# Reordered pipeline tail of the layer-norm stages on Pool, Activation and Vector, with the last tile's scaling on Vector

A Trainium2 kernel in raw Bass, reviewed for correctness before it was run.

## The reference

~~~python
import numpy as np
import jax
import jax.numpy as jnp
def _softmax(x, axis=-1):
    return jax.nn.softmax(x, axis=axis)
def _gelu(x):
    return jax.nn.gelu(x, approximate=True)
def _silu(x):
    return jax.nn.silu(x)
def _sigmoid(x):
    return jax.nn.sigmoid(x)
def _layernorm(x, axis=-1, eps=1e-05):
    m = jnp.mean(x, axis=axis, keepdims=True)
    v = jnp.var(x, axis=axis, keepdims=True)
    return (x - m) / jnp.sqrt(v + eps)
def _scatter_add(tgt, idx, src, axis=0):
    return tgt.at[idx].add(src)
def _segment_sum(src, seg, n):
    return jax.ops.segment_sum(src, seg, n)
kernel_name = 'mk_cond_seq_d1_seqx_r4_557c2a'
def setup_inputs(seed: int=0):
    np.random.seed(seed)
    _w = jnp.asarray
    def _rec_inputs():
        import jax
        import jax.numpy as jnp
        _rk = jax.random.key(seed)
        x = -1.528e-05 + 0.9999 * jax.random.normal(jax.random.fold_in(_rk, 1), (64, 64, 512), jnp.float32)
        _lenS = 64 - jax.random.randint(jax.random.fold_in(_rk, 7), (64,), 0, max(1, 64 // 4) + 1, jnp.int32)
        _lenS2 = 64 - jax.random.randint(jax.random.fold_in(_rk, 8), (64,), 0, max(1, 64 // 4) + 1, jnp.int32)
        itok_B_1_2 = jax.random.randint(jax.random.fold_in(_rk, 11), (64,), 1, 3, jnp.int32)
        return (x, itok_B_1_2)
    x, itok_B_1_2 = _rec_inputs()
    def _L0_cond_setup():
        import jax, jax.numpy as jnp
        import numpy as np
        B, S, H = (8, 512, 512)
        BN = 256
        E = 3
        LN_EPS = 1e-05
        key = jax.random.key(seed)
        ks = jax.random.split(key, 8)
        stream = jax.random.randint(ks[0], (B,), 0, E, dtype=jnp.int32)
        hidden_states = jax.random.normal(ks[1], (B, S, H), dtype=jnp.float32)
        W_down = jax.random.normal(ks[2], (E, H, BN), dtype=jnp.float32) * 0.02
        b_down = jnp.zeros((E, BN), dtype=jnp.float32)
        W_up = jax.random.normal(ks[3], (E, BN, H), dtype=jnp.float32) * 0.02
        b_up = jnp.zeros((E, H), dtype=jnp.float32)
        ln_w = jnp.ones((E, H), dtype=jnp.float32)
        ln_b = jnp.zeros((E, H), dtype=jnp.float32)
        return {'stream': stream, 'hidden_states': hidden_states, 'W_down': W_down, 'b_down': b_down, 'W_up': W_up, 'b_up': b_up, 'ln_w': ln_w, 'ln_b': ln_b}
    _L0_cond_all = _L0_cond_setup()
    _L0_cond_in = {k: v for k, v in _L0_cond_all.items() if k in ('W_down', 'b_down', 'W_up', 'b_up', 'ln_w', 'ln_b')}
    del _L0_cond_all
    return {'x': x, 'itok_B_1_2': itok_B_1_2, 'L0_cond_W_down': _L0_cond_in['W_down'], 'L0_cond_b_down': _L0_cond_in['b_down'], 'L0_cond_W_up': _L0_cond_in['W_up'], 'L0_cond_b_up': _L0_cond_in['b_up'], 'L0_cond_ln_w': _L0_cond_in['ln_w'], 'L0_cond_ln_b': _L0_cond_in['ln_b']}
def reference(x, itok_B_1_2, L0_cond_W_down, L0_cond_b_down, L0_cond_W_up, L0_cond_b_up, L0_cond_ln_w, L0_cond_ln_b):
    import jax
    import jax.numpy as jnp
    def _L0_cond_ref(stream, hidden_states, W_down, b_down, W_up, b_up, ln_w, ln_b):
        import jax, jax.numpy as jnp
        import numpy as np
        B, S, H = (8, 512, 512)
        BN = 256
        E = 3
        LN_EPS = 1e-05
        Wd = W_down[stream]
        bd = b_down[stream]
        Wu = W_up[stream]
        bu = b_up[stream]
        g = ln_w[stream]
        b = ln_b[stream]
        residual = hidden_states
        h = jnp.einsum('bsh,bhk->bsk', hidden_states, Wd) + bd[:, None, :]
        h = jax.nn.gelu(h, approximate=False)
        h = jnp.einsum('bsk,bkh->bsh', h, Wu) + bu[:, None, :]
        h = residual + h
        mean = jnp.mean(h, axis=-1, keepdims=True)
        var = jnp.mean(jnp.square(h - mean), axis=-1, keepdims=True)
        h = (h - mean) * jax.lax.rsqrt(var + LN_EPS)
        return h * g[:, None, :] + b[:, None, :]
    x = _L0_cond_ref(itok_B_1_2, x, L0_cond_W_down, L0_cond_b_down, L0_cond_W_up, L0_cond_b_up, L0_cond_ln_w, L0_cond_ln_b)
    return x
_drawn_inputs = setup_inputs
def setup_inputs(seed=0):
    import zlib
    import numpy as np
    out = dict(_drawn_inputs(seed))
    spreads = {'L0_cond_b_down': (0.0, 0.413),
     'L0_cond_b_up': (0.0, 0.1),
     'L0_cond_ln_w': (1.0, 0.2),
     'L0_cond_ln_b': (0.0, 0.1)}
    factors = {}
    for name, (base, spread) in spreads.items():
        noise = np.random.default_rng([zlib.crc32(name.encode()), seed]).standard_normal(out[name].shape)
        drawn = base * np.exp(spread * noise) if base else spread * noise
        out[name] = jnp.asarray(drawn.astype(out[name].dtype))
    for name, factor in factors.items():
        out[name] = (out[name] * factor).astype(out[name].dtype)
    return out
~~~

## The kernel before

This version passed the check below.

~~~python
from contextlib import ExitStack
import concourse.bass as bass
from concourse import mybir
F32 = mybir.dt.float32
F32R = mybir.dt.float32r
I32 = mybir.dt.int32
ALU = mybir.AluOpType
ACT = mybir.ActivationFunctionType
P = 128
LN_EPS = 1e-5
def adapter_program(nc, x, itok, w_down, b_down, w_up, b_up, ln_w, ln_b, out):
    B, S, H = x.shape
    E, _, BN = w_down.shape
    assert 2 * S == P and H % P == 0 and BN % P == 0 and B & (B - 1) == 0
    KH = H // P
    KB = BN // P
    TILES = (B + E - 1) // 2
    SLOTS = 2 * TILES
    CODE = E * B
    RANGE = 256
    TO_EVEN = 1.5 * 2 ** 24
    E_MASK = RANGE // B - 1
    assert CODE <= RANGE and RANGE * SLOTS < 2 ** 24
    DEEP = 4
    FAR = 8
    STORE_A_LAG = 13
    STORE_LAG = 6
    WARM_UPS = 11
    W2 = 6
    PAR = 2
    with ExitStack() as ctx:
        def sb(name, shape, dt=F32):
            return ctx.enter_context(nc.sbuf_tensor(name, shape, dt))
        def ps(name, shape, dt=F32):
            return ctx.enter_context(nc.psum_tensor(name, shape, dt))
        def sem(name):
            return ctx.enter_context(nc.semaphore(name))
        ident = sb("ident", [P, P])
        ones_r = sb("ones_r", [2, P], F32R)
        half_neg = sb("half_neg", [P, 1])
        act_warm = sb("act_warm", [P, 1])
        before = sb("before", [B, B])
        slot_row = sb("slot_row", [B, SLOTS])
        batch_col = sb("batch_col", [B, 1])
        is_row1 = sb("is_row1", [2, 1])
        sign_row = sb("sign_row", [2, 1])
        wd = sb("wd", [P, E, KH, BN])
        wd_hi = sb("wd_hi", [P, E * KH * BN], F32R)
        wd_lo = sb("wd_lo", [P, E * KH * BN], F32R)
        wu = sb("wu", [P, E, KB, H])
        wu_hi = sb("wu_hi", [P, E * KB * H], F32R)
        wu_lo = sb("wu_lo", [P, E * KB * H], F32R)
        bd = sb("bd", [2, E * BN])
        bd_hi = sb("bd_hi", [2, E * BN], F32R)
        bd_rest = sb("bd_rest", [2, E * BN])
        bd_parts = sb("bd_parts", [2, E * BN], F32R)
        bu_rows = sb("bu_rows", [P, E * H])
        lnw_rows = sb("lnw_rows", [P, E * H])
        lnb_rows = sb("lnb_rows", [P, E * H])
        itok_all_i = sb("itok_all_i", [B, B], I32)
        itok_all = sb("itok_all", [B, B])
        itok_own = sb("itok_own", [B, 1])
        sort_a = sb("sort_a", [B, B])
        sort_c = sb("sort_c", [B, B])
        sort_b = sb("sort_b", [B, E, B])
        rank = sb("rank", [B, 1])
        count = sb("count", [B, E - 1])
        even_off = sb("even_off", [B, E - 1])
        behind = sb("behind", [B, E - 1])
        sort_d = sb("sort_d", [B, E - 1])
        ahead = sb("ahead", [B, 1])
        pos = sb("pos", [B, 1])
        code_col = sb("code_col", [B, 1])
        key_col = sb("key_col", [B, 1])
        onehot = sb("onehot", [B, SLOTS])
        key_filled = sb("key_filled", [1, 1 + SLOTS], I32)
        slot_batch = sb("slot_batch", [1, SLOTS], I32)
        io_table = sb("io_table", [1, 3 * (TILES + STORE_A_LAG)], I32)
        tile_expert = sb("tile_expert", [1, TILES], I32)
        zero_row = sb("zero_row", [1, SLOTS])
        key_f = sb("key_f", [1, 1 + SLOTS])
        slot_same = sb("slot_same", [1, SLOTS])
        slot_batch_f = sb("slot_batch_f", [1, SLOTS])
        slot_store = sb("slot_store", [1, SLOTS], I32)
        xs = sb("xs", [P, FAR, H])
        xb = sb("xb", [P, DEEP, H])
        xT_hi = sb("xT_hi", [P, PAR, KH * P], F32R)
        xT_lo = sb("xT_lo", [P, PAR, KH * P], F32R)
        g = sb("g", [P, PAR, BN])
        gT_hi = sb("gT_hi", [P, PAR, KB * P], F32R)
        gT_lo = sb("gT_lo", [P, PAR, KB * P], F32R)
        r = sb("r", [P, DEEP, H])
        r_sum = sb("r_sum", [P, DEEP])
        r_nmean = sb("r_nmean", [P, DEEP])
        sq_junk = sb("sq_junk", [P, H])
        sq_sum = sb("sq_sum", [P, DEEP])
        var_eps = sb("var_eps", [P, DEEP])
        rstd = sb("rstd", [P, DEEP])
        normed = sb("normed", [P, PAR, H])
        scaled = sb("scaled", [P, PAR, H])
        res = sb("res", [P, FAR, H])
        xT_ps = [ps(f"xT_ps{i}", [P, KH * P]) for i in range(PAR)]
        h_ps = [ps(f"h_ps{i}", [P, 512]) for i in range(PAR)]
        gT_ps = [ps(f"gT_ps{i}", [P, 512]) for i in range(PAR)]
        y_ps = [ps(f"y_ps{i}", [P, H]) for i in range(PAR)]
        key_ps = gT_ps[1]
        itok_in = sem("itok_in")
        wd_in = [sem(f"wd_in{e}") for e in range(E)]
        wu_in = [sem(f"wu_in{e}") for e in range(E)]
        bd_in = sem("bd_in")
        bu_in = sem("bu_in")
        lnw_in = sem("lnw_in")
        lnb_in = sem("lnb_in")
        const_raw = sem("const_raw")
        const_ready = sem("const_ready")
        sorting = sem("sorting")
        key_ready = sem("key_ready")
        slots_ready = sem("slots_ready")
        w_hi_ready = sem("w_hi_ready")
        wd_lo_ready = sem("wd_lo_ready")
        wu_lo_ready = sem("wu_lo_ready")
        bd_step = sem("bd_step")
        x_in = [sem(f"x_in{i}") for i in range(FAR)]
        xT_ready = sem("xT_ready")
        xhi_ready = sem("xhi_ready")
        xlo_ready = sem("xlo_ready")
        h_ready = sem("h_ready")
        g_ready = sem("g_ready")
        gT_ready = sem("gT_ready")
        ghi_ready = sem("ghi_ready")
        glo_ready = sem("glo_ready")
        y_ready = sem("y_ready")
        xb_ready = sem("xb_ready")
        r_ready = sem("r_ready")
        nmean_ready = sem("nmean_ready")
        sq_ready = sem("sq_ready")
        var_ready = sem("var_ready")
        rstd_ready = sem("rstd_ready")
        normed_ready = sem("normed_ready")
        scaled_ready = sem("scaled_ready")
        res_ready = sem("res_ready")
        stored = [sem(f"stored{i}") for i in range(FAR)]
        def ds(start, n):
            return bass.ds(start, n)
        def loaded(eng, table, at, most):
            return nc.values_load(table[0:1, ds(at, 1)], engines=[eng.engine], min_val=0, max_val=most,
                                  skip_runtime_bounds_check_because="the sort clamps the experts, and so all codes")
        def expert_of(eng, t):
            return loaded(eng, tile_expert, t, E - 1)
        def landed_count(t, c):
            return 32 * (t // FAR + 1) if isinstance(t, int) else t * (32 // FAR) + 32 - (32 // FAR) * (c % FAR)
        def tiles(eng, step, first, last, unroll):
            whole = (last + 1 - first) // unroll
            with eng.Fori(0, whole) as k:
                for c in range(unroll):
                    step(k * unroll + (first + c), (first + c) % unroll)
            for t in range(first + whole * unroll, last + 1):
                step(t, t % unroll)
        def load_w_down(eng, e):
            eng.dma_start(wd[:, e, :, :], w_down[e].rearrange("(c p) n -> p c n", p=P)).then_inc(wd_in[e], 16)
        def load_w_up(eng, e):
            eng.dma_start(wu[:, e, :, :], w_up[e].rearrange("(c p) n -> p c n", p=P)).then_inc(wu_in[e], 16)
        def w_down_low(eng, e):
            part = slice(e * KH * BN, (e + 1) * KH * BN)
            return eng.tensor_tensor(wd_lo[:, part], wd[:, e, :, :].rearrange("p c n -> p (c n)"),
                                     wd_hi[:, part].bitcast(F32), ALU.subtract)
        def w_up_low(eng, e):
            part = slice(e * KB * H, (e + 1) * KB * H)
            return eng.tensor_tensor(wu_lo[:, part], wu[:, e, :, :].rearrange("p c n -> p (c n)"),
                                     wu_hi[:, part].bitcast(F32), ALU.subtract)
        block = ctx.enter_context(nc.Block())
        @block.sync
        def _(sp):
            sp.dma_start(itok_all_i[:], itok.rearrange("(a b) -> a b", a=1).broadcast_to([B, B])).then_inc(itok_in, 16)
            for e in range(0, E, 2):
                load_w_down(sp, e)
            sp.wait_ge(slots_ready, 2)
            io_regs = [sp.alloc_register(f"io{i}") for i in range(3)]
            def entries(t, first, n):
                sp.reg_load(io_regs[:n], io_table[0:1, ds(3 * t + first, n)])
                return [sp.snap(reg, min_val=0, max_val=B - 1) for reg in io_regs[:n]]
            def load(t, c, batches):
                if not isinstance(t, int) or t >= FAR:
                    sp.wait_ge(xT_ready, t - FAR + 1)
                    sp.wait_ge(xb_ready, t - FAR + 1)
                for half in range(2):
                    sp.dma_start(xs[half * S:(half + 1) * S, c % FAR, :],
                                 x[ds(batches[half], 1), :, :].rearrange("a s h -> (a s) h")).then_inc(x_in[c % FAR], 16)
            def store(t, c, batch):
                sp.wait_ge(res_ready, t + 1)
                sp.dma_start(out[ds(batch, 1), :, :].rearrange("a s h -> (a s) h"), res[0:S, c % FAR, :],
                             bounds_check="skip_entire_dma").then_inc(stored[c % FAR], 16)
            vectors = {2: (bu_rows, b_up, bu_in), 3: (lnw_rows, ln_w, lnw_in), 4: (lnb_rows, ln_b, lnb_in)}
            for t in range(STORE_A_LAG):
                load(t, t, entries(t, 0, 2))
                if t + 1 < E:
                    load_w_up(sp, t + 1)
                if t in vectors:
                    rows, vec, landed = vectors[t]
                    sp.dma_start(rows[:], vec.rearrange("(a e) h -> a (e h)", a=1).broadcast_to([P, E * H])).then_inc(landed, 16)
            sp.wait_ge(slots_ready, 3)
            def body(t, c):
                batch_a, batch_b, out_a = entries(t, 0, 3)
                load(t, c, (batch_a, batch_b))
                store(t - STORE_A_LAG, c + 2 * FAR - STORE_A_LAG, out_a)
            tiles(sp, body, STORE_A_LAG, TILES - 1, 8)
            for t in range(TILES - STORE_A_LAG, TILES):
                store(t, t, *entries(t + STORE_A_LAG, 2, 1))
            for i in range(FAR):
                sp.wait_ge(stored[i], 32 * len(range(i, TILES, FAR)))
        @block.gpsimd
        def _(pool):
            pool.memset(ident[:], 0.0).then_inc(const_raw, 1)
            pool.memset(before[:], 0.0).then_inc(const_raw, 1)
            pool.memset(half_neg[:], -0.5).then_inc(const_ready, 1)
            pool.iota(slot_row[:], pattern=[[1, SLOTS]], base=0, channel_multiplier=0,
                      allow_small_or_imprecise_dtypes=True).then_inc(const_ready, 1)
            pool.iota(batch_col[:], pattern=[[0, 1]], base=0, channel_multiplier=1,
                      allow_small_or_imprecise_dtypes=True).then_inc(const_ready, 1)
            pool.iota(is_row1[:], pattern=[[0, 1]], base=0, channel_multiplier=1,
                      allow_small_or_imprecise_dtypes=True).then_inc(const_ready, 1)
            pool.iota(sign_row[:], pattern=[[0, 1]], base=1, channel_multiplier=-2,
                      allow_small_or_imprecise_dtypes=True).then_inc(const_ready, 1)
            pool.wait_ge(const_raw, 2)
            pool.affine_select(out=before[:], in_=before[:], compare_op=ALU.is_ge, fill=1.0, base=0,
                               pattern=[[1, B]], channel_multiplier=-1).then_inc(const_ready, 1)
            pool.affine_select(out=ident[:], in_=ident[:], compare_op=ALU.not_equal, fill=1.0, base=0,
                               pattern=[[-1, P]], channel_multiplier=1).then_inc(const_ready, 1)
            for e in range(E - 1):
                pool.wait_ge(w_hi_ready, e + 1)
                w_down_low(pool, e).then_inc(wd_lo_ready, 1)
            pool.wait_ge(slots_ready, 2)
            def add_bias(t, c):
                e = expert_of(pool, t)
                pool.wait_ge(x_in[c % FAR], landed_count(t, c))
                if not isinstance(t, int) or t >= DEEP:
                    pool.wait_ge(r_ready, t - DEEP + 1)
                pool.tensor_tensor(xb[:, c % DEEP, :], xs[:, c % FAR, :], bu_rows[:, ds(e * H, H)],
                                   ALU.add).then_inc(xb_ready, 1)
            def power(t, c):
                pool.wait_ge(var_ready, t + 1)
                pool.tensor_tensor(rstd[:, c % DEEP:c % DEEP + 1], var_eps[:, c % DEEP:c % DEEP + 1], half_neg[:],
                                   ALU.pow).then_inc(rstd_ready, 1)
            def scale(t, c):
                e = expert_of(pool, t)
                pool.wait_ge(normed_ready, t + 1)
                if not isinstance(t, int) or t >= PAR:
                    pool.wait_ge(res_ready, t - PAR + 1)
                pool.tensor_tensor(scaled[:, c % PAR, :], normed[:, c % PAR, :], lnw_rows[:, ds(e * H, H)],
                                   ALU.mult).then_inc(scaled_ready, 1)
            pool.wait_ge(w_hi_ready, E + 2)
            w_up_low(pool, 1).then_inc(wu_lo_ready, 1)
            pool.wait_ge(bu_in, 16)
            for t in range(4):
                add_bias(t, t)
            pool.wait_ge(lnw_in, 16)
            def body(t, c):
                power(t, c)
                add_bias(t + 4, c + 4)
                scale(t, c)
            body(0, 0)
            tiles(pool, body, 1, TILES - 5, 8)
            for t in range(TILES - 4, TILES):
                power(t, t)
                scale(t, t)
        @block.scalar
        def _(act):
            act.dma_start(bd[:], b_down.rearrange("(a e) n -> a (e n)", a=1).broadcast_to([2, E * BN])).then_inc(bd_in, 16)
            for e in range(1, E, 2):
                load_w_down(act, e)
            load_w_up(act, 0)
            act.wait_ge(const_ready, 1)
            act.activation(act_warm[:], half_neg[:], ACT.Gelu)
            def store(t, c):
                batch = nc.values_load(slot_store[0:1, ds(2 * t + 1, 1)], engines=[act.engine], min_val=0, max_val=B - 1,
                                       skip_runtime_bounds_check_because="the DMA checks it: beyond B - 1 it skips")
                act.wait_ge(res_ready, t + 1)
                act.dma_start(out[ds(batch, 1), :, :].rearrange("a s h -> (a s) h"), res[S:P, c % FAR, :],
                              bounds_check="skip_entire_dma").then_inc(stored[c % FAR], 16)
            def x_hi(t, c):
                act.wait_ge(xT_ready, t + 1)
                act.copy(xT_hi[:, c % PAR, :], xT_ps[c % PAR][:]).then_inc(xhi_ready, 1)
            def gelu(t, c):
                act.wait_ge(h_ready, t + 1)
                act.activation(g[:, c % PAR, :], h_ps[c % PAR][:, 0:BN], ACT.Gelu).then_inc(g_ready, 1)
            def g_hi(t, c):
                act.wait_ge(gT_ready, t + 1)
                act.copy(gT_hi[:, c % PAR, :], gT_ps[c % PAR][:, 0:BN]).then_inc(ghi_ready, 1)
            def square(t, c):
                act.wait_ge(nmean_ready, t + 1)
                if not isinstance(t, int) or t >= 1:
                    act.wait_ge(sq_ready, t)
                act.activation(sq_junk[:], r[:, c % DEEP, :], ACT.Square, bias=r_nmean[:, c % DEEP:c % DEEP + 1],
                               accum_out=sq_sum[:, c % DEEP:c % DEEP + 1]).then_inc(sq_ready, 1)
            for e in range(E):
                act.wait_ge(wd_in[e], 16)
                act.copy(wd_hi[:, e * KH * BN:(e + 1) * KH * BN],
                         wd[:, e, :, :].rearrange("p c n -> p (c n)")).then_inc(w_hi_ready, 1)
            def wu_high(e):
                act.wait_ge(wu_in[e], 16)
                act.copy(wu_hi[:, e * KB * H:(e + 1) * KB * H],
                         wu[:, e, :, :].rearrange("p c n -> p (c n)")).then_inc(w_hi_ready, 1)
            wu_high(0)
            x_hi(0, 0)
            wu_high(1)
            x_hi(1, 1)
            wu_high(2)
            gelu(0, 0)
            x_hi(2, 2)
            def body(t, c):
                g_hi(t - 1, c + 7)
                if not isinstance(t, int) or t >= STORE_LAG:
                    store(t - STORE_LAG, c + 2 * FAR - STORE_LAG)
                gelu(t, c)
                x_hi(t + 2, c + 2)
                if not isinstance(t, int) or t >= 2:
                    square(t - 2, c + 6)
            act.wait_ge(slots_ready, 3)
            for t in range(1, STORE_LAG + 2):
                body(t, t)
            tiles(act, body, STORE_LAG + 2, TILES - 3, 8)
            for t in range(TILES - 2, TILES + STORE_LAG):
                if t - 1 < TILES:
                    g_hi(t - 1, t - 1)
                if t < TILES:
                    gelu(t, t)
                if t - 2 < TILES:
                    square(t - 2, t - 2)
                store(t - STORE_LAG, t - STORE_LAG)
        @block.vector
        def _(dve):
            steps = [0]
            def link(ins):
                steps[0] += 1
                ins.then_inc(sorting, 1)
                dve.wait_ge(sorting, steps[0])
            dve.memset(key_filled[0:1, 0:1], -1)
            dve.memset(zero_row[:], 0.0)
            dve.memset(ones_r[:].bitcast(F32), 1.0).then_inc(bd_step, 1)
            dve.wait_ge(const_ready, 7)
            dve.wait_ge(itok_in, 16)
            link(dve.tensor_scalar(itok_all[:], itok_all_i[:], 0.0, float(E - 1), ALU.max, ALU.min))
            link(dve.scalar_tensor_tensor(out=sort_c[:], in0=itok_all[:], scalar=1.0, in1=ident[0:B, 0:B],
                                          op0=ALU.mult, op1=ALU.mult, accum_out=itok_own[:]))
            dve.scalar_tensor_tensor(out=sort_a[:], in0=itok_all[:], scalar=itok_own[:], in1=before[:],
                                     op0=ALU.is_equal, op1=ALU.mult, accum_out=rank[:])
            for e in range(E - 1):
                dve.tensor_scalar(behind[:, e:e + 1], itok_own[:], float(e + 1), None, ALU.is_ge)
            for e in range(E - 1):
                last = dve.tensor_scalar(sort_b[:, e, :], itok_all[:], float(e), None, ALU.is_equal, ALU.add,
                                         accum_out=count[:, e:e + 1])
            link(last)
            link(dve.tensor_scalar(even_off[:], count[:], 0.5, TO_EVEN, ALU.add, ALU.add))
            dve.tensor_scalar(code_col[:], itok_own[:], float(B), batch_col[:], ALU.mult, ALU.add)
            link(dve.scalar_tensor_tensor(out=sort_d[:], in0=even_off[:], scalar=-TO_EVEN, in1=behind[:],
                                          op0=ALU.add, op1=ALU.mult, accum_out=ahead[:]))
            link(dve.tensor_tensor(pos[:], rank[:], ahead[:], ALU.add))
            dve.tensor_scalar(key_col[:], pos[:], float(RANGE), code_col[:], ALU.mult, ALU.add)
            dve.tensor_scalar(onehot[:], slot_row[:], pos[:], None, ALU.is_equal).then_inc(key_ready, 1)
            dve.wait_ge(key_ready, 2)
            link(dve.tensor_tensor_scan(key_filled[:, 1:1 + SLOTS], key_ps[0:1, 0:SLOTS], zero_row[:], 0.0, ALU.max, ALU.max))
            io_view = io_table[:].rearrange("p (t n) -> p t n", n=3)
            dve.tensor_scalar(io_view[:, 0:TILES, 0:2], key_filled[:, 1:1 + SLOTS].rearrange("p (t n) -> p t n", n=2),
                              B - 1, None, ALU.bitwise_and).then_inc(slots_ready, 1)
            dve.tensor_scalar(tile_expert[:], key_filled[:, 1:1 + SLOTS:2], B.bit_length() - 1, E_MASK,
                              ALU.logical_shift_right, ALU.bitwise_and).then_inc(slots_ready, 1)
            dve.tensor_copy(key_f[:], key_filled[:])
            link(dve.tensor_scalar(slot_batch[:], key_filled[:, 1:1 + SLOTS], B - 1, None, ALU.bitwise_and))
            link(dve.tensor_copy(slot_batch_f[:], slot_batch[:]))
            link(dve.tensor_tensor(slot_same[:], key_f[:, 1:1 + SLOTS], key_f[:, 0:SLOTS], ALU.is_equal))
            link(dve.scalar_tensor_tensor(out=slot_store[:], in0=slot_same[:], scalar=float(B), in1=slot_batch_f[:],
                                     op0=ALU.mult, op1=ALU.add))
            dve.tensor_copy(io_view[:, STORE_A_LAG:, 2], slot_store[:, 0:SLOTS:2]).then_inc(slots_ready, 1)
            dve.wait_ge(bd_in, 16)
            dve.tensor_copy(bd_hi[:], bd[:]).then_inc(bd_step, 1)
            dve.tensor_scalar(bd_rest[:], bd[:], is_row1[:], None, ALU.mult).then_inc(bd_step, 1)
            dve.wait_ge(bd_step, 3)
            dve.scalar_tensor_tensor(out=bd_parts[:], in0=bd_hi[:].bitcast(F32), scalar=sign_row[:],
                                     in1=bd_rest[:], op0=ALU.mult, op1=ALU.add).then_inc(bd_step, 1)
            dve.wait_ge(w_hi_ready, E)
            w_down_low(dve, E - 1).then_inc(wd_lo_ready, 1)
            def x_lo(t, c):
                dve.wait_ge(xhi_ready, t + 1)
                dve.tensor_tensor(xT_lo[:, c % PAR, :], xT_ps[c % PAR][:], xT_hi[:, c % PAR, :].bitcast(F32),
                                  ALU.subtract).then_inc(xlo_ready, 1)
            def g_lo(t, c):
                dve.wait_ge(ghi_ready, t + 1)
                dve.tensor_tensor(gT_lo[:, c % PAR, :], gT_ps[c % PAR][:, 0:BN], gT_hi[:, c % PAR, :].bitcast(F32),
                                  ALU.subtract).then_inc(glo_ready, 1)
            def residual(t, c):
                dve.wait_ge(y_ready, t + 1)
                dve.wait_ge(xb_ready, t + 1)
                dve.scalar_tensor_tensor(out=r[:, c % DEEP, :], in0=y_ps[c % PAR][:], scalar=1.0, in1=xb[:, c % DEEP, :],
                                         op0=ALU.mult, op1=ALU.add,
                                         accum_out=r_sum[:, c % DEEP:c % DEEP + 1]).then_inc(r_ready, 1)
            def minus_mean(t, c):
                dve.wait_ge(r_ready, t + 1)
                dve.tensor_scalar(r_nmean[:, c % DEEP:c % DEEP + 1], r_sum[:, c % DEEP:c % DEEP + 1], -1.0 / H, None,
                                  ALU.mult).then_inc(nmean_ready, 1)
            def variance(t, c):
                dve.wait_ge(sq_ready, t + 1)
                dve.tensor_scalar(var_eps[:, c % DEEP:c % DEEP + 1], sq_sum[:, c % DEEP:c % DEEP + 1], 1.0 / H, LN_EPS,
                                  ALU.mult, ALU.add).then_inc(var_ready, 1)
            def normalise(t, c):
                dve.wait_ge(rstd_ready, t + 1)
                if not isinstance(t, int) or t >= PAR:
                    dve.wait_ge(scaled_ready, t - PAR + 1)
                dve.tensor_scalar(normed[:, c % PAR, :], r[:, c % DEEP, :], r_nmean[:, c % DEEP:c % DEEP + 1],
                                  rstd[:, c % DEEP:c % DEEP + 1], ALU.add, ALU.mult).then_inc(normed_ready, 1)
            def shift(t, c):
                if isinstance(t, int) and t == 0:
                    dve.wait_ge(lnb_in, 16)
                e = expert_of(dve, t)
                dve.wait_ge(scaled_ready, t + 1)
                if not isinstance(t, int) or t >= FAR:
                    dve.wait_ge(stored[c % FAR], landed_count(t - FAR, c))
                dve.tensor_tensor(res[:, c % FAR, :], scaled[:, c % PAR, :], lnb_rows[:, ds(e * H, H)],
                                  ALU.add).then_inc(res_ready, 1)
            def wu_low(e):
                dve.wait_ge(w_hi_ready, E + e + 1)
                w_up_low(dve, e).then_inc(wu_lo_ready, 1)
            x_lo(0, 0)
            wu_low(0)
            x_lo(1, 1)
            wu_low(2)
            x_lo(2, 2)
            g_lo(0, 0)
            def body(t, c):
                def due(tile, low=0):
                    return not isinstance(t, int) or low <= tile < TILES
                if due(t - 1):
                    residual(t - 1, c + 7)
                if due(t - 2):
                    variance(t - 2, c + 6)
                if due(t):
                    g_lo(t, c)
                if due(t - 1):
                    minus_mean(t - 1, c + 7)
                if due(t + 2):
                    x_lo(t + 2, c + 2)
                if due(t - 3):
                    shift(t - 3, c + 5)
                if due(t - 2):
                    normalise(t - 2, c + 6)
            for t in range(1, 11):
                body(t, t % 8)
            tiles(dve, body, 11, TILES - 3, 8)
            for t in range(TILES - 2, TILES + 3):
                body(t, t % 8)
        @block.tensor
        def _(pe):
            pe.wait_ge(key_ready, 1)
            pe.matmul(key_ps[0:1, 0:SLOTS], key_col[:], onehot[:], start=True, stop=True).then_inc(key_ready, 1)
            def warm_up(times):
                for _ in range(times):
                    pe.matmul(h_ps[1][:, 0:P], ident[:], ident[:], start=True, stop=True)
            warm_up(WARM_UPS)
            expert_regs = [pe.alloc_register(f"expert{i}") for i in range(2)]
            def experts_from(t):
                pe.reg_load(expert_regs, tile_expert[0:1, ds(t, 2)])
                return [pe.snap(reg, min_val=0, max_val=E - 1) for reg in expert_regs]
            def transpose_x(t, c):
                pe.wait_ge(x_in[c % FAR], landed_count(t, c))
                for k in range(KH):
                    mm = pe.transpose(xT_ps[c % PAR][:, k * P:(k + 1) * P], xs[:, c % FAR, k * P:(k + 1) * P], ident[:])
                mm.then_inc(xT_ready, 1)
            def down(t, c, e):
                w0 = e * (KH * BN)
                pe.wait_ge(xlo_ready, t + 1)
                h = h_ps[c % PAR][:, 0:BN]
                pe.matmul(h, ones_r[:], bd_parts[:, ds(e * BN, BN)], start=True, stop=False)
                for x_half, w_half in ((xT_hi, wd_hi), (xT_hi, wd_lo), (xT_lo, wd_hi)):
                    for k in range(KH):
                        mm = pe.matmul(h, x_half[:, c % PAR, k * P:(k + 1) * P], w_half[:, ds(w0 + k * BN, BN)],
                                       start=False, stop=(x_half is xT_lo and k == KH - 1))
                mm.then_inc(h_ready, 1)
            def transpose_g(t, c):
                pe.wait_ge(g_ready, t + 1)
                for k in range(KB):
                    mm = pe.transpose(gT_ps[c % PAR][:, k * P:(k + 1) * P], g[:, c % PAR, k * P:(k + 1) * P], ident[:])
                mm.then_inc(gT_ready, 1)
            def up(t, c, e):
                w0 = e * (KB * H)
                if not isinstance(t, int) or t >= PAR:
                    pe.wait_ge(r_ready, t - PAR + 1)
                pe.wait_ge(glo_ready, t + 1)
                for n, (g_half, w_half) in enumerate(((gT_hi, wu_hi), (gT_hi, wu_lo), (gT_lo, wu_hi))):
                    for k in range(KB):
                        mm = pe.matmul(y_ps[c % PAR][:], g_half[:, c % PAR, k * P:(k + 1) * P],
                                       w_half[:, ds(w0 + k * H, H)], start=(n == 0 and k == 0),
                                       stop=(n == 2 and k == KB - 1))
                mm.then_inc(y_ready, 1)
            pe.wait_ge(slots_ready, 2)
            transpose_x(0, 0)
            warm_up(W2)
            transpose_x(1, 1)
            pe.wait_ge(bd_step, 4)
            pe.wait_ge(wd_lo_ready, E)
            down(0, 0, expert_of(pe, 0))
            transpose_x(2, 2)
            e0, e1 = experts_from(0)
            transpose_g(0, 0)
            down(1, 1, e1)
            transpose_x(3, 3)
            pe.wait_ge(wu_lo_ready, E)
            up(0, 0, e0)
            def body(t, c):
                e_up, e_down = experts_from(t)
                transpose_g(t, c)
                down(t + 1, c + 1, e_down)
                if not isinstance(t, int) or t + 3 < TILES:
                    transpose_x(t + 3, c + 3)
                up(t, c, e_up)
            body(1, 1)
            tiles(pe, body, 2, TILES - 4, 8)
            body(TILES - 3, TILES - 3)
            body(TILES - 2, TILES - 2)
            e_up = expert_of(pe, TILES - 1)
            transpose_g(TILES - 1, TILES - 1)
            up(TILES - 1, TILES - 1, e_up)
_INS = ['x', 'itok_B_1_2', 'L0_cond_W_down', 'L0_cond_b_down', 'L0_cond_W_up', 'L0_cond_b_up', 'L0_cond_ln_w',
        'L0_cond_ln_b']
def kernel(**inputs):
    import numpy as _np
    import concourse.bacc as _bacc
    from concourse import mybir as _mybir
    from concourse.bass_utils import run_bass_kernel_spmd as _run
    nc = _bacc.Bacc("TRN2", target_bir_lowering=False, num_devices=1)
    arrays, args = {}, []
    for name in _INS:
        a = _np.ascontiguousarray(inputs[name])
        arrays[f"in_{name}_dram"] = a
        args.append(nc.dram_tensor(f"in_{name}_dram", a.shape, _mybir.dt.from_np(a.dtype), kind="ExternalInput").ap())
    shape = inputs['x'].shape
    args.append(nc.dram_tensor("out_dram", shape, _mybir.dt.float32, kind="ExternalOutput").ap())
    adapter_program(nc, *args)
    r = _run(nc, [arrays], core_ids=[0])
    return r.results[0]["out_dram"]
~~~

## The change

The change shortens the drain of the tile pipeline after the steady loops. On Activation and Vector, the generic epilogue loops become explicit sequences that put the critical chain of the last tile (residual, mean, square, variance, normalise) ahead of older stores and shifts. Pool computes the last tile's reciprocal root before it scales the tile before. Vector does the last tile's `ln_w` multiply itself, so Pool and Vector scale the final two tiles side by side.

~~~diff
--- before.py
+++ after.py
@@ -259,10 +259,13 @@
                 add_bias(t + 4, c + 4)
                 scale(t, c)
             body(0, 0)
             tiles(pool, body, 1, TILES - 5, 8)
-            for t in range(TILES - 4, TILES):
+            last = TILES - 1
+            for t in range(last - 3, last):
                 power(t, t)
+                if t == last - 1:
+                    power(last, last)
                 scale(t, t)
         @block.scalar
         def _(act):
             act.dma_start(bd[:], b_down.rearrange("(a e) n -> a (e n)", a=1).broadcast_to([2, E * BN])).then_inc(bd_in, 16)
@@ -318,16 +321,23 @@
             act.wait_ge(slots_ready, 3)
             for t in range(1, STORE_LAG + 2):
                 body(t, t)
             tiles(act, body, STORE_LAG + 2, TILES - 3, 8)
-            for t in range(TILES - 2, TILES + STORE_LAG):
-                if t - 1 < TILES:
-                    g_hi(t - 1, t - 1)
-                if t < TILES:
-                    gelu(t, t)
-                if t - 2 < TILES:
-                    square(t - 2, t - 2)
-                store(t - STORE_LAG, t - STORE_LAG)
+            last = TILES - 1
+            g_hi(last - 2, last - 2)
+            gelu(last - 1, last - 1)
+            square(last - 3, last - 3)
+            store(last - 7, last - 7)
+            g_hi(last - 1, last - 1)
+            gelu(last, last)
+            square(last - 2, last - 2)
+            g_hi(last, last)
+            square(last - 1, last - 1)
+            store(last - 6, last - 6)
+            store(last - 5, last - 5)
+            square(last, last)
+            for t in range(last - 4, TILES):
+                store(t, t)
         @block.vector
         def _(dve):
             steps = [0]
             def link(ins):
@@ -406,8 +416,13 @@
                 if not isinstance(t, int) or t >= PAR:
                     dve.wait_ge(scaled_ready, t - PAR + 1)
                 dve.tensor_scalar(normed[:, c % PAR, :], r[:, c % DEEP, :], r_nmean[:, c % DEEP:c % DEEP + 1],
                                   rstd[:, c % DEEP:c % DEEP + 1], ALU.add, ALU.mult).then_inc(normed_ready, 1)
+            def scale(t, c):
+                e = expert_of(dve, t)
+                dve.wait_ge(normed_ready, t + 1)
+                dve.tensor_tensor(scaled[:, c % PAR, :], normed[:, c % PAR, :], lnw_rows[:, ds(e * H, H)],
+                                  ALU.mult).then_inc(scaled_ready, 1)
             def shift(t, c):
                 if isinstance(t, int) and t == 0:
                     dve.wait_ge(lnb_in, 16)
                 e = expert_of(dve, t)
@@ -444,10 +459,26 @@
                     normalise(t - 2, c + 6)
             for t in range(1, 11):
                 body(t, t % 8)
             tiles(dve, body, 11, TILES - 3, 8)
-            for t in range(TILES - 2, TILES + 3):
-                body(t, t % 8)
+            body(TILES - 2, (TILES - 2) % 8)
+            last = TILES - 1
+            residual(last - 1, last - 1)
+            variance(last - 2, last - 2)
+            g_lo(last, last)
+            minus_mean(last - 1, last - 1)
+            shift(last - 3, last - 3)
+            normalise(last - 2, last - 2)
+            variance(last - 1, last - 1)
+            residual(last, last)
+            minus_mean(last, last)
+            normalise(last - 1, last - 1)
+            shift(last - 2, last - 2)
+            variance(last, last)
+            normalise(last, last)
+            scale(last, last)
+            shift(last - 1, last - 1)
+            shift(last, last)
         @block.tensor
         def _(pe):
             pe.wait_ge(key_ready, 1)
             pe.matmul(key_ps[0:1, 0:SLOTS], key_col[:], onehot[:], start=True, stop=True).then_inc(key_ready, 1)
~~~

## The check

The check is the build for the chip, then a run in the instruction-level simulator with its race detector on. The run must end, and the outputs must be finite and agree with the reference within bounds. The ways it can end:

A. it passes
B. a data race: two accesses to the same memory (SBUF, PSUM or DRAM) that nothing orders, a PSUM bank conflict among them
C. a semaphore race: a wait that different increments can meet, or an increment or clear that is not ordered with a wait and can change what the wait sees
D. deadlock or hang: instructions wait on each other for ever, whether the build finds the cycle, the simulator stops, or the run times out
E. NaN or inf turns up in an output or on the way
F. wrong values: finite, but they differ from the reference by more than the check allows
G. a read of memory that was never written or still holds another tile's data, or an access out of bounds
H. the build refuses the kernel: no space, an operand or instruction that the hardware rules do not allow, or a check of the builder such as low-precision accumulation
I. the chip stops the program with an error

## The review, before the run

Sizes: B=64, E=3, so TILES=33, SLOTS=66, last=32. PAR=2, DEEP=4, FAR=8.

**Coverage of the tail**
- Pool runs power 29..32 and scale 29..31. Vector runs scale(32). Each occurs once.
- Activation runs g_hi 30, 31, 32; gelu 31, 32; square 29..32; stores 25, 26, 27, then 28..32. This is the set the old loop ran.
- Vector, after `body(31, 7)`, runs residual 31, 32; variance 30..32; g_lo 32; minus_mean 31, 32; normalise 30..32; shift 29..32. It is complete, and x_lo ended at 32.
- Passing c=t is safe: every index is taken modulo 2, 4 or 8.

**Deadlock**
- `power(32)` now precedes `scale(31)` on Pool and needs variance(32). Vector reaches that after normalise(31) and shift(30).
- shift(30) needs scale(30), which Pool issues before power(31). Nothing before variance(32) needs scale(31).
- square(32) needs minus_mean(32), which needs up(32), which needs g_lo(32). All are issued earlier.
- ACT's stores 26 and 27 ahead of square(32) need shifts 26 and 27, both done in earlier bodies. shift(29..32) need stores 21..24, which are also earlier. No cycle.

**Buffers**
- `normed` slot 0: normalise(32) waits `scaled_ready` >= 31, so Pool's scale(30) has read it.
- `scaled` slot 0: scale(32) drops Pool's `res_ready` wait. shift(30) precedes it on Vector, and scale(32) waits for normalise(32), issued after that shift.
- `rstd`, `var_eps` and `r` slot 0: tile 28's readers finish before tile 32's writers, through the waits on `var_ready`, `rstd_ready` and `sq_ready`.
- scale(32) reading normalise(32)'s output has its wait, `normed_ready` >= 33. The Trainium skill's VectorE page says same-engine order alone would not protect it.
- `lnw_rows`: Vector never waits on `lnw_in`, but Pool did before its first scale, and Vector has waited on `scaled_ready` since.
- PSUM: g_lo(32) waits on ACT's copy, residual(32) waits on `y_ready`. No new bank overlap.
- Numerics: the same multiply on another engine. Experts come from the same `tile_expert`.

**The place that deserves least trust: `scaled_ready`**

Before the change only Pool incremented it, in tile order, so a value of t+1 meant that scales 0..t were done. Now Pool adds 32 increments (tiles 0..31) and Vector adds one, for tile 32. Vector's tail is `scale(last, last)`, `shift(last - 1, last - 1)`, `shift(last, last)`.

shift(31) executes `dve.wait_ge(scaled_ready, t + 1)`, that is >= 32, after Vector's own increment has been issued. Two sets reach 32: Pool's scales 0..31, or Pool's scales 0..30 plus Vector's scale(32). The second set lets shift(31) read `scaled[:, 1, :]` while Pool may still be writing it.

Looking for an order that closes this:
- normalise(32) waits `rstd_ready` >= 33, which is power(32). On Pool that comes before scale(31).
- normalise(32)'s `scaled_ready` wait is only >= 31, which is scale(30).
- scale(32) waits only on `normed_ready`.
- shift(31)'s `stored[7]` wait concerns tile 23.

None of them requires scale(31).

Timing does not hide it either. After power(32), Pool runs scale(31): with the skill's GPSIMD figure of about 2.6 cycles per element, 512 elements take roughly 1.1 µs. Vector runs normalise(32), about 0.4 µs, and scale(32), about 0.7 µs. The two increments land close together and either may be first.

shift(32)'s wait for 33 is sound, as it needs every increment. `wd_lo_ready` also mixes Pool and Vector, but it is waited on only at its full total E. The fault is specific to a partial count over two unordered producers. A separate semaphore for Vector's scale, or shift(31) placed before scale(32), would cure it.

The wait precedes the racing read, so the ambiguous wait is the likelier first report. The unordered access to `scaled` slot 1 is the other candidate.

Chances: A 7%, B 18%, C 70%, D 1%, E 0.5%, F 2%, G 0.5%, H 0.5%, I 0.5%.

Forecast: C

## The result

The version failed with a semaphore race.

~~~text
SemaphoreRace: DVE (I-2711) waits for semaphore $144 scaled_ready >= 32, which can be met by Pool (I-1329) (incremented it to 32) and also by DVE (I-2700) (incremented it to 33): on hardware the wait may pass after either.
~~~

## Why

**What the message names**

With x of shape (64, 64, 512) and E = 3, TILES is 33 and `last` is 32.

- The DVE wait for 32 is in `shift(last - 1, last - 1)`, tile 31: `dve.wait_ge(scaled_ready, t + 1)`. The other reader of this semaphore on Vector, `normalise`, waits for t - PAR + 1. That would be 32 only at tile 33, which does not exist.
- Vector's only increment of `scaled_ready` is the new `scale(last, last)`, tile 32. It is the DVE increment to 33.
- Pool's increments cover tiles 0 to 31 in order, so its increment to 32 is its 32nd, `scale(31)`.

**The fault**

Before the change Pool alone incremented `scaled_ready`, so a value of n meant that tiles 0 to n - 1 were scaled. After it Pool adds 32 and Vector adds 1. The line in `shift` kept its old threshold.

A count of 32 can now be Pool's tiles 0 to 31. It can also be Pool's tiles 0 to 30 plus Vector's tile 32. Only the first says that `scaled[:, 1, :]` holds tile 31.

Two moved pieces make the second case possible.

- Vector's order is `scale(last, last)`, then `shift(last - 1, last - 1)`. The foreign increment therefore comes before the partial wait.
- Pool now issues `power(last, last)` before `scale(t, t)` for tile 31. Vector's tile-32 chain is released by `rstd_ready` at 33, and that no longer implies that tile 31 has been scaled. The `scaled_ready` wait in `normalise(last, last)` asks only for 31, which is tile 30.

In the simulated run Pool took the count to 32 and Vector then took it to 33. The detector objects because nothing in the code forces that order.

**The repair (none is shown; not run)**

The smallest change is to make the wait in `shift(last - 1, last - 1)` ask for the full total, `last + 1` = 33. The count reaches 33 only when both producers have finished, so the read of slot 1 is then truly ordered. For this wait that would be a cure and not just silence.

The version that passed already relies on this form. `wd_lo_ready` takes increments from Pool and Vector with nothing between them, and PE waits for all of them with `pe.wait_ge(wd_lo_ready, E)`. The cost is that `shift` for tile 31 also waits for Vector's own multiply.

Other candidates, also not run:

- Give Vector's multiply a semaphore of its own and let `shift(last, last)` wait on that. This keeps the overlap in full.
- Place `shift(last - 1, last - 1)` before `scale(last, last)`.
- Put `power(last, last)` back behind `scale` of tile 31 on Pool. This too should restore the order, but it gives up the gain on Pool.

**What has no part in it**

Activation's rewritten tail, and the order of `residual`, `variance` and `minus_mean` on Vector, do not touch `scaled_ready`.

**What is not settled**

The message is only the first report. Whether a memory race on `scaled`, or any other fault, would follow once this wait is mended is not shown.

## On a chip

It can do harm: if Vector's increment lands first, `shift` for tile 31 may read `scaled[:, 1, :]` while it still holds tile 29's rows or is half written, and finite wrong rows go to the output. This rests on the code and on the tool's words "on hardware the wait may pass after either"; no chip run is shown, and in the simulated run Pool's increment came first.

## The review in hindsight

The review was right, in the letter and in the place. The deciding step was to recount `scaled_ready` by producer after the change, "Pool adds 32 increments (tiles 0..31) and Vector adds one", and then to write out both sets that reach the threshold of `shift(31)`.

It then looked for an order that would close the gap. Its note on `power(32)`, "On Pool that comes before scale(31)", is what rules out the chain through `rstd_ready`. It also told this partial wait apart from `shift(32)`'s wait and from `wd_lo_ready`, both of which ask for the full total.

Its 18% on a data race was a fair second place, since the wait guards a real read of `scaled` slot 1. The reason it gave for preferring C, that the ambiguous wait comes before the racing read, agrees with the report.

Its remedies left out the plain one of waiting for 33. The timing estimate was not needed: the run had Pool first, and the check failed all the same.

## What to carry to other kernels

When work moves from one engine to another and still increments the same semaphore, recount every wait on that semaphore by producer. A wait for less than the full total is sound only if the code fixes which increments can have arrived. A wait for the sum of all the increments that the semaphore ever gets does not have this ambiguity; the passing version waits on `wd_lo_ready` in that way. Check also whether a reordering in the same change removed the chain that used to put one producer behind the other.
